# A change to a kernel

A Trainium2 kernel in raw Bass for eight cores. Each change is traced through the code before it is run; then its result is given, and at the end why.

## The inputs

From the reference program:

~~~python
kernel_name = 'mk_recurrent_d1_jaxref_1024_700f85'
~~~

The reference program's inputs, by name, type and shape, before any split over the cores:

~~~text
L0_attn_hidden_states: float32 [16, 2048, 1024]
L0_attn_Wq: float32 [1024, 1024]
L0_attn_Wk: float32 [1024, 1024]
L0_attn_Wv: float32 [1024, 1024]
L0_attn_Wc: float32 [1024, 1024]
L0_attn_terrace_mix: float32 [64]
L0_attn_index_decays: float32 [16, 64]
L0_attn_mega_decays: float32 [16]
L0_ffn_w_gate: int32 [3072, 1024]
L0_ffn_w_up: int32 [3072, 1024]
L0_ffn_w_down: int32 [1024, 3072]
~~~

## The kernel

This version passes the check below. Parts that the changes do not touch are left out, as marked.

~~~python
import numpy as np
import ml_dtypes
import concourse.bass as bass
import concourse.mybir as mybir
from concourse.bass_utils import run_bass_kernel_spmd
F32 = mybir.dt.float32
BF16 = mybir.dt.bfloat16
I32 = mybir.dt.int32
U8 = mybir.dt.uint8
AF = mybir.ActivationFunctionType
ALU = mybir.AluOpType
AXX = mybir.AxisListType.X
bf = ml_dtypes.bfloat16
NB, L, D, H, DH, SEG, R, NCH, FF = 2, 2048, 1024, 16, 64, 64, 32, 16, 3072
EPS_LN = 1e-5
EPS_W = 1e-5
NEG = -1e30
LN2 = 0.6931471805599453
C_TANH = 1.0 / 254.0
C_OUT = 0.5 / 127.0 ** 3
NHC = 24
PERM = [15 - j // 2 if j % 2 == 0 else j // 2 for j in range(16)]
POS = {c: j for j, c in enumerate(PERM)}
UNITS = [(0, 0, "W", 0, 0), (1, 1, "H", 15, 0), (2, 2, "H", 1, 0), (3, 0, "H", 15, 1), (4, 1, "H", 14, 0),
# ... lines 25 to 29 left out
UNIT_AT = {u[0]: u for u in UNITS}
PIECES = [u for u in UNITS if u[2] != "T"]
NPC = len(PIECES)
PIDX = {(k, c, a): x for x, (h, sl, k, c, a) in enumerate(PIECES)}
G_END = (PIDX[("H", 3, 0)] + 1, NPC)
CW = 576
def pcs_table():
    out = []
    for pos in range(16):
        c = PERM[pos]
        for part, k0, k1 in ((0, 0, min(8, c)), (1, 8, c)):
            for g in range(4):
                if k0 + g < k1:
                    out.append((pos, part, g, k0 // 4, (k1 - k0 - g + 3) // 4, k0 + g))
        if c > 0:
            out.append((pos, 2, (c - 1) % 4, (c - 1) // 4, 0, c - 1))
        out.append((pos, 3, c % 4, c // 4, 1, c))
    return out
PCS = pcs_table()
PCS_END = [max(x for x, u in enumerate(PCS) if u[2] == g) for g in range(4)]
E_OFF = {c: 64 * c * (c - 1) for c in range(16)}
E_LEN = 64 * 16 * 15
def piece_span(c, part):
    return (0, min(1024, 128 * c)) if part == 0 else (1024, 128 * c - 1024)
def vw_table():
    out = []
    for m in range(16):
        out.append((1, m, max(16, 2 * m + 1), 7 + m // 2, 9 + m // 2))
    for m in range(8):
        out.append((0, m, 0 if m == 0 else 2 * m + 1, 17 + m // 2, 23 + m // 4))
    return out
VW = vw_table()
NVW = len(VW)
NVB = 8
NWG = 4
SH = 12
HS_PCS = (31, 32, 34, 35)
HS_PCE, HS_W, HS_WE = 4, 5, 6
HS_KVE = (25, 17)
HS_Y = (28, 20)
HS_YE = (29, 21)
class Chain:
    def __init__(self, eng, sem):
        self.eng, self.sem, self.n = eng, sem, 0
        self.at = (sem, 0)
    def did(self, inst, sem=None, count=0):
        if sem is None:
            self.n += 1
            sem, count = self.sem, self.n
        inst.then_inc(sem, 1)
        self.at = (sem, count)
    def ready(self):
        self.after(self.at)
    def after(self, at):
        if at[1] > 0:
            self.eng.wait_ge(*at)
class K:
    def __init__(self):
# ... lines 88 to 90 left out
        self._alloc_psum()
        names = ["bar", "const", "su_a", "su_v", "su_p", "vself", "aself", "pself",
                 "wv", "wvr", "wst", "wc", "cl", "cs0", "cs1", "cs2", "cs3", "cd0", "cd1", "cd2", "cd3",
                 "st", "mv", "rs", "lnx", "lntr", "lncp", "xns",
# ... lines 95 to 101 left out
        self.sem = {n: nc.alloc_semaphore("s_" + n) for n in names}
    def _declare_io(self):
        nc = self.nc
        t = lambda n, s, d, k: nc.dram_tensor(n, s, d, kind=k).ap()
# ... lines 106 to 136 left out
        self.vD = t("vD", [NB, 8, 128, NCH * 128], BF16, i)
        self.yD = t("yD", [NB, 8, 128, L], BF16, i)
        self.gD = t("gD", [NB, L, D], BF16, i)
    def _alloc_sbuf(self):
        nc = self.nc
        A = lambda n, s, d: nc.alloc_sbuf_tensor(n, s, d).ap()
        self.id_sb = A("id_sb", [128, 128], BF16)
        self.half_sb = A("half_sb", [128, 2], F32)
        self.hm_sb = A("hm_sb", [128, SEG], BF16)
        self.hu_sb = A("hu_sb", [128, 128], BF16)
        self.wm0_sb = A("wm0_sb", [128, 192], BF16)
        self.wm_sb = A("wm_sb", [128, 192], BF16)
        self.zero_sb = A("zero_sb", [128, 128], BF16)
        self.tw_col = A("tw_col", [128, 1], F32)
        self.omt = A("omt", [128, SEG], F32)
        self.eid2 = A("eid2", [128, 2 * H], F32)
        self.T4 = A("T4", [128, H * 128], BF16)
        self.Call = A("Call", [128, 3 * CW], BF16)
        self.nm = [A("nm%d" % i, [128, 48], F32) for i in range(2)]
        self.acc = [A("acc%d" % i, [128, 64], F32) for i in range(2)]
        self.nmin = A("nmin", [128, 8], F32)
        self.diff = [A("diff%d" % i, [128, 24], F32) for i in range(2)]
        self.f = [A("f%d" % i, [128, 24], F32) for i in range(2)]
        self.facc = A("facc", [128, 24], F32)
        self.fr = A("fr", [128, 24], F32)
        self.rr = A("rr", [128, 16], F32)
        self.rt = [A("rt%d" % i, [128, 8], F32) for i in range(2)]
        SIZE = 201472
        pool = A("pool", [128, SIZE], U8)
        views = {BF16: pool.bitcast(BF16), F32: pool.bitcast(F32)}
        width = {BF16: 2, F32: 4}
        self.at = 0
        def carve(n, dt):
            o = self.at // width[dt]
            self.at += n * width[dt]
            assert self.at <= SIZE, (self.at, SIZE)
            return views[dt][:, o:o + n]
        self.at = 16 * 1024
        self.tmr_sb = carve(SEG, F32)
        self.idc_sb = carve(H, F32)
        self.idr_sb = carve(H * SEG, F32)
        self.mdr_sb = carve(H, F32)
        self.pw_sb = carve(128, F32)
        self.bd_sb = carve(128, F32)
        self.lnm = carve(H, F32)
        self.mega = carve(H, F32)
        self.eid1 = carve(H, F32)
        self.sh = carve(H, F32)
        self.d0 = carve(512, F32)
        self.d1 = carve(512, F32)
        self.norm = carve(512, F32)
        self.tpow = [carve(128, F32) for _ in range(2)]
        self.tnrm = carve(128, F32)
        assert self.at <= 40 * 1024
        self.at = 0
        self.xf = [carve(D, F32) for _ in range(8)]
        self.tf = [carve(D, F32) for _ in range(2)]
        self.wc_sb = carve(8 * D, BF16)
        self.at = 40 * 1024
        self.wv_sb = carve(8 * D, BF16)
        self.yf = [carve(8 * 512, BF16) for _ in range(2)]
        self.gf = [carve(D, BF16) for _ in range(4)]
        assert self.at <= 84736
        self.at = 84736
        self.wqk_sb = [carve(2 * D, BF16) for _ in range(8)]
        x_at = self.at
        self.xin = [carve(D, F32) for _ in range(6)]
        self.xn = carve(8 * L, BF16)
        self.q_st = [carve(L // 2, BF16) for _ in range(2)]
        self.qt_st = [carve(L // 2, BF16) for _ in range(2)]
        self.k_st = [carve(L // 2, BF16) for _ in range(2)]
        self.kt_st = [carve(L // 2, BF16) for _ in range(2)]
        self.v_st = [carve(D, BF16) for _ in range(3)]
        self.bn = carve(4 * 12, F32)
        self.mv = [carve(8, F32) for _ in range(2)]
        self.rstd = [carve(4, F32) for _ in range(2)]
        self.nmr = [carve(4, F32) for _ in range(2)]
        self.xt = [carve(D, BF16) for _ in range(1)]
        self.at = 80 * 1024
        self.xt.append(carve(D, BF16))
        self.at = 0
        self.qd = [carve(L, BF16) for _ in range(2)]
        self.kd = [carve(L, BF16) for _ in range(2)]
        self.qtd = [carve(L, BF16) for _ in range(2)]
        self.kt = [carve(L, BF16) for _ in range(2)]
        self.v = [carve(L, BF16) for _ in range(2)]
        self.E = carve(E_LEN + 384, BF16)
        self.Ew = carve(16 * 256, BF16)
        self.Ews = [carve(1024, BF16) for _ in range(2)]
        assert self.at <= 85 * 1024
        self.EwT = carve(6 * 768, BF16)
        self.pcs_sb = carve(512, BF16)
        self.w2 = carve(1024, BF16)
        self.vwb = [carve(1024, BF16) for _ in range(NVB)]
        self.kv_sb = [carve(512, BF16) for _ in range(2)]
        self.y_st = [carve(512, BF16) for _ in range(2)]
        assert self.at <= x_at
        self.at = x_at
        self.xb = carve(8 * 512, BF16)
        self.wgu = [carve(2048, BF16) for _ in range(NWG)]
        self.wd = carve(NHC * 512, BF16)
        self.h = carve(NHC * 512, BF16)
        self.th = [carve(512, F32) for _ in range(2)]
        self.t2 = carve(512, F32)
        self.ag = carve(512, F32)
        self.g_st = [carve(512, BF16) for _ in range(2)]
    def _alloc_psum(self):
        nc = self.nc
        P = lambda n, s, d: nc.alloc_psum_tensor(n, s, d).ap()
        self.ps_s = P("ps_s", [128, 2048], F32)
        self.ps_xy = P("ps_xy", [128, 1024], F32)
        self.ps_pm = P("ps_pm", [128, 1024], F32)
        self.ps_x, self.ps_y = self.ps_xy[:, 0:512], self.ps_xy[:, 512:1024]
        self.ps_p, self.ps_m = self.ps_pm[:, 0:512], self.ps_pm[:, 512:1024]
        self.slot = [self.ps_s[:, 0:1024], self.ps_s[:, 1024:2048]]
        self.ps_mb = self.ps_m.bitcast(BF16)
        self.ps_pb = self.ps_p.bitcast(BF16)
        self.ring = (self.slot[0], self.slot[1], self.ps_p)
    def barrier(self, e, k):
        e.drain().then_inc(self.sem["bar"], 1)
        e.wait_ge(self.sem["bar"], 5 * (k + 1))
    def build(self):
        with self.nc.Block() as blk:
            @blk.tensor
            def _(t):
                self.pe_program(t)
            @blk.vector
            def _(v):
                self.dve_program(v)
            @blk.scalar
            def _(s):
                self.act_program(s)
            @blk.gpsimd
            def _(g):
                self.pool_program(g)
            @blk.sync
            def _(sy):
                self.sp_program(sy)
        return self.nc
    def wtile(self, kk):
        return (kk // 2) * 512 + (kk % 2) * 192
    def dup(self, t):
        return t.unsqueeze(2).broadcast_to([128, t.shape[1], 2])
    def pool_program(self, g):
        s = self.sem
        g.memset(self.zero_sb, 0.0).then_inc(s["su_p"], 1)
        g.memset(self.Call, 0.0).then_inc(s["su_p"], 1)
        g.wait_ge(s["x3"], 16)
        for p in range(8):
            if p == 1:
                g.wait_ge(s["x5"], 16)
            if p >= 2:
                g.wait_ge(s["lnx"], 4 + p)
            g.dma_start(out=self.wqk_sb[p], in_=self.wqkT[p]).then_inc(s["wp%d" % p], 16)
        g.wait_ge(s["lnx"], NCH)
        g.dma_start(out=self.wv_sb, in_=self.wvT).then_inc(s["wv"], 16)
        for b in range(NB):
            if b > 0:
                self.pool_out(g, b - 1)
            g.wait_ge(s["lntr"], NCH * (b + 1))
            for par in range(2):
                g.memset(self.Ews[par], 0.0)
            g.memset(self.Ew, 0.0).then_inc(s["su_p"], 1)
            g.wait_ge(s["su_p"], 3 + b)
            self.barrier(g, 2 * b)
            self.pool_main(g, b)
            self.barrier(g, 2 * b + 1)
        self.pool_out(g, NB - 1)
    def pool_out(self, g, b):
        s = self.sem
        for lc in range(NCH):
            it = b * NCH + lc
            g.wait_ge(s["sx"], it + 1)
            g.wait_ge(s["fx%d" % (lc % 8)], 16 * (2 * b + lc // 8 + 1))
            g.tensor_tensor(out=self.xf[lc % 8], in0=self.tf[lc % 2], in1=self.xf[lc % 8],
                            op=ALU.add).then_inc(s["xo"], 1)
    def pool_gu(self, g, u):
        s = self.sem
        if u >= NWG:
            g.wait_ge(s["gu"], 2 * (u - NWG + 1))
            g.wait_ge(s["cs%d" % (u % NWG)], 16 * (u // NWG))
        g.dma_start(out=self.wgu[u % NWG], in_=self.wguT[u]).then_inc(s["lc%d" % (u % NWG)], 16)
    def pool_wd(self, g, dh):
        s = self.sem
        for q in range(4):
            if dh == 1:
                if q < 3:
                    g.wait_ge(s["wf"], q + 1)
                else:
                    g.wait_ge(s["dn"], 4)
                g.wait_ge(s["cd%d" % q], 16)
            g.dma_start(out=self.wd[:, 3072 * q:3072 * q + 3072].rearrange("p (u m) -> p u m", u=6),
                        in_=self.wdT[6 * q:6 * q + 6, :, 512 * dh:512 * dh + 512].rearrange("u p m -> p u m")
                        ).then_inc(s["pd%d" % q], 16)
    def pool_main(self, g, b):
        s = self.sem
        if b == 0:
            for u in range(NWG - 1):
                self.pool_gu(g, u)
            self.pool_wd(g, 0)
        for i in range(17):
            n = b * H + i
            for hs in range(32):
                kind, u, part = self.ffn_part(16 * i + hs // 2 - SH)
                if b == 0 and hs % 2 == 0:
                    if kind == "gu" and part == 1 and u + NWG - 1 < NHC:
                        self.pool_gu(g, u + NWG - 1)
                    if kind == "dn" and u == 3 and part == 1:
                        self.pool_wd(g, 1)
                if i < 16 and hs in (20, 22):
                    self.pool_ews(g, b, n, (hs - 20) // 2)
                if i > 0 and hs in (1, 3):
                    self.pool_ews(g, b, n - 1, 2 + hs // 2)
                if i == 16 and hs == 4:
                    g.wait_ge(s["pcs"], 4 * H * (b + 1))
                    g.dma_start(out=self.wc_sb.rearrange("p (c m) -> p c m", c=8),
                                in_=self.wcT).then_inc(s["wc"], 16)
                self.pool_ffn(g, b, i, hs)
    def ewt_at(self, n, q):
        return 768 * (q + 4 * (n % 2) if q < 2 else q)
    def pool_ews(self, g, b, n, q):
        s = self.sem
        gq = 4 * n + q
        g.wait_ge(s["rt"], 2 * n + q // 2 + 1)
        if gq - 2 >= 4 * b * H:
            g.wait_ge(s["ewt"], gq - 1)
        g.tensor_tensor(
            out=self.Ews[q % 2].rearrange("p (c m) -> p c m", c=4)[:, :, 64:256],
            in0=self.Ew[:, 1024 * q:1024 * q + 1024].rearrange("p (c m) -> p c m", c=4)[:, :, 64:256],
            in1=self.rt[q // 2][:, 4 * (q % 2):4 * (q % 2) + 4].unsqueeze(2).broadcast_to([128, 4, 192]),
            op=ALU.mult).then_inc(s["ews"], 1)
    def pool_ffn(self, g, b, i, hs):
        s = self.sem
        o = self.dn_done(i, hs)
        if o is None:
            return
        blk = o // 8
        O = 32 * b + o
        tc, dh = o % 4, (o % 8) // 4
        t0 = 512 * blk + 128 * tc
        g.wait_ge(s["g"], O + 1)
        g.dma_start(out=self.gD[b, t0:t0 + 128, 512 * dh:512 * dh + 512],
                    in_=self.g_st[o % 2]).then_inc(s["go%d" % (o % 2)], 16)
    def ffn_part(self, p):
        if p < 0 or p >= 256:
            return ("no", 0, 0)
        blk, G, q = p // 64, (p // 16 % 4) * 4 + p % 16 // 4, p % 4
        if G < 12:
            return ("gu", blk * NHC + 2 * G + q // 2, q % 2)
        return ("dn", blk * 8 + 2 * (G - 12) + q // 2, q % 2)
    def dn_done(self, i, hs):
        kind, u, part = self.ffn_part(i * 16 + hs // 2 - 1 - SH)
        return u if hs % 2 == 0 and kind == "dn" and part == 1 else None
    def sp_program(self, sy):
        s = self.sem
        for dst, src in ((self.id_sb, self.c_id), (self.tmr_sb, self.tm_row)):
            sy.dma_start(out=dst, in_=src).then_inc(s["const"], 16)
        for lc in range(6):
            self.sp_x(sy, 0, lc)
        for b in range(NB):
            if b == 0:
                self.sp_late(sy)
                self.sp_xn(sy, 0, 0)
            else:
                self.sp_out(sy, b - 1)
                sy.wait_ge(s["s"], NCH * b)
                sy.dma_start(out=self.wv_sb, in_=self.scr_v).then_inc(s["wvr"], 16)
                for p in range(4, 8):
                    self.sp_wqk(sy, p)
            for p in range(16):
                half, w = p // 8, 16 * b + p
                j = p % 2
                cols = slice(1024 * half, 1024 * half + 1024)
                sy.wait_ge(s["qe"], w + 1)
                sy.dma_start(out=self.qD[b, p % 8][:, cols], in_=self.q_st[j]).then_inc(s["sq%d" % j], 16)
                sy.dma_start(out=self.qtD[b, p % 8][:, cols], in_=self.qt_st[j]).then_inc(s["sq%d" % j], 16)
                sy.wait_ge(s["ke"], w + 1)
                sy.dma_start(out=self.kD[b, p % 8][:, cols], in_=self.k_st[j]).then_inc(s["sq%d" % j], 16)
                if p > 0:
                    self.sp_kt(sy, b, p - 1)
                if p in (1, 5, 9):
                    self.sp_xn(sy, b, (p + 3) // 4)
                if b == 0 and p >= 8:
                    sy.wait_ge(s["wp%d" % (p - 8)], 16)
                    sy.dma_start(out=self.scr_qk[p - 8], in_=self.wqk_sb[p - 8]).then_inc(s["wst"], 16)
            if b == 0:
                sy.wait_ge(s["wv"], 16)
# ... lines 424 to 443 left out
            if b == 0:
                sy.wait_ge(s["wst"], 16 * 9)
            self.barrier(sy, 2 * b)
            self.sp_main(sy, b)
            self.barrier(sy, 2 * b + 1)
        self.sp_out(sy, NB - 1)
        for k in range(8):
            sy.wait_ge(s["fo%d" % k], 32 * NB)
    def sp_late(self, sy):
        s = self.sem
        for dst, src in ((self.half_sb, self.c_half), (self.hm_sb, self.c_hm), (self.hu_sb, self.c_hu),
                         (self.wm0_sb, self.c_wm0), (self.wm_sb, self.c_wm), (self.tw_col, self.tm_col),
                         (self.idc_sb, self.idec_c), (self.idr_sb, self.idec_r),
                         (self.mdr_sb, self.mdec_r), (self.pw_sb, self.c_pw), (self.bd_sb, self.c_bd)):
            sy.dma_start(out=dst, in_=src).then_inc(s["cl"], 16)
    def sp_wqk(self, sy, p):
        sy.dma_start(out=self.wqk_sb[p], in_=self.scr_qk[p]).then_inc(self.sem["wr%d" % p], 16)
    def sp_x(self, sy, b, lc):
        s = self.sem
        sy.dma_start(out=self.xin[lc % 6],
                     in_=self.x[b, lc * 128:lc * 128 + 128, :]).then_inc(s["x%d" % (lc % 6)], 16)
    def x_count(self, b, lc):
        return b * len(range(lc % 6, NCH, 6)) + lc // 6 + 1
    def sp_xf(self, sy, b, u):
        s = self.sem
        lc = self.out_chunk(u)
        if u >= 8:
            sy.wait_ge(s["fo%d" % (u % 8)], 16 * (2 * b + u // 8))
        sy.dma_start(out=self.xf[u % 8], in_=self.x[b, lc * 128:lc * 128 + 128, :]).then_inc(s["fx%d" % (u % 8)], 16)
    def sp_gf(self, sy, b, u):
        s = self.sem
        lc = self.out_chunk(u)
        if u >= 4:
            sy.wait_ge(s["sx"], b * NCH + u - 3)
        if u == 4:
            for j in range(2):
                sy.wait_ge(s["go%d" % j], 16 * 16 * (b + 1))
        sy.dma_start(out=self.gf[u % 4], in_=self.gD[b, lc * 128:lc * 128 + 128, :]).then_inc(s["fg%d" % (u % 4)], 16)
    def out_chunk(self, u):
        return (u + 8) % 16
    def sp_yf(self, sy, b, k):
        s = self.sem
        q = (k + 2) % 4
        if k >= 2:
            sy.wait_ge(s["s"], b * NCH + 4 * (k - 1))
        if k == 2:
            sy.wait_ge(s["yo0"], 32 * (b + 1) * H)
        sy.dma_start(out=self.yf[k % 2].rearrange("p (c m) -> p c m", c=8),
                     in_=self.yD[b].rearrange("c p m -> p c m")[:, :, 512 * q:512 * q + 512]
                     ).then_inc(s["fy%d" % (k % 2)], 16)
# ... lines 494 to 510 left out
    def v_count(self, b, n, j):
        return b * len(range(j, NCH, 3)) + len(range(j, n, 3))
    def sp_xn(self, sy, b, q):
        s = self.sem
        sy.wait_ge(s["lncp"], b * NCH + 4 * q + 4)
        sy.dma_start(out=self.xnD[b, q].rearrange("p (c m) -> p c m", c=8),
                     in_=self.xn.rearrange("p (c m) -> p c m", c=8)[:, :, 512 * q:512 * q + 512]
                     ).then_inc(s["xns"], 16)
    def sp_kt(self, sy, b, p):
        s = self.sem
        sy.wait_ge(s["kte"], 16 * b + p + 1)
        cols = slice(1024 * (p // 8), 1024 * (p // 8) + 1024)
        sy.dma_start(out=self.ktD[b, p % 8][:, cols], in_=self.kt_st[p % 2]).then_inc(s["skt%d" % (p % 2)], 16)
    def sp_main(self, sy, b):
# ... lines 525 to 529 left out
        for i in range(17):
# ... lines 531 to 534 left out
            for c in range(NCH):
# ... lines 536 to 552 left out
                    sy.wait_ge(s["gu"], 2 * 4 * NHC * (b + 1))
                    for lc in range(6):
                        self.sp_x(sy, b + 1, lc)
                if i == 16 and c == 7:
                    sy.wait_ge(s["ewt"], 4 * H * (b + 1))
                    for j in range(2):
                        sy.wait_ge(s["go%d" % j], 16 * (16 * b + 12))
                    for u in range(4):
                        self.sp_gf(sy, b, u)
                if i == 16 and c == 11:
                    sy.wait_ge(s["yo1"], 32 * H * (b + 1))
                    for k in range(2):
                        self.sp_yf(sy, b, k)
    def sp_cast(self, sy, kind, u, part):
        s = self.sem
        if kind == "gu" and part == 1 and u < NHC:
            sy.wait_ge(s["lc%d" % (u % NWG)], 16 * (u // NWG + 1))
            sy.dma_start(out=self.scr_gu[u], in_=self.wgu[u % NWG]).then_inc(s["cs%d" % (u % NWG)], 16)
            if 4 <= u < 8:
                self.sp_wds(sy, u - 4, 0)
        if kind == "dn" and part == 0 and 4 <= u < 8:
            self.sp_wds(sy, u - 4, 1)
    def sp_wds(self, sy, q, dh):
        s = self.sem
        sy.wait_ge(s["pd%d" % q], 16 * (dh + 1))
        sy.dma_start(out=self.scr_wd[dh, :, 6 * q:6 * q + 6, :],
                     in_=self.wd[:, 3072 * q:3072 * q + 3072].rearrange("p (u m) -> p u m", u=6)
                     ).then_inc(s["cd%d" % q], 16)
    def sp_heads(self, sy, b, i):
        s = self.sem
        n = b * H + i
        j = i % 2
        if i >= 2:
            sy.wait_ge(s["S"], NPC * (n - 1))
        p, r0 = i // 2, 64 * (i % 2)
        for half in range(2):
            sy.dma_start(out=self.qd[j][64 * half:64 * half + 64, :],
                         in_=self.qD[b, p, r0:r0 + 64, :]).then_inc(s["ld%d" % j], 16)
            sy.dma_start(out=self.kd[j][64 * half:64 * half + 64, :],
                         in_=self.kD[b, p, r0:r0 + 64, :]).then_inc(s["ld%d" % j], 16)
    def sp_qt(self, sy, b, i):
        s = self.sem
        n = b * H + i
        j = i % 2
        p, r0 = i // 2, 64 * (i % 2)
        if i >= 2:
            sy.wait_ge(s["y"], 2 * (n - 1))
        for half in range(2):
            sy.dma_start(out=self.qtd[j][64 * half:64 * half + 64, :],
                         in_=self.qtD[b, p, r0:r0 + 64, :]).then_inc(s["lt%d" % j], 16)
        if i % 2 == 0:
            if i >= 4:
                sy.wait_ge(s["y"], 2 * (n - 2))
            sy.dma_start(out=self.kt[p % 2], in_=self.ktD[b, p]).then_inc(s["lk%d" % (p % 2)], 16)
            sy.dma_start(out=self.v[p % 2], in_=self.vD[b, p]).then_inc(s["lk%d" % (p % 2)], 16)
    def sp_gu(self, sy, b, u):
        s = self.sem
        U = 4 * NHC * b + u
        if U >= NWG:
            sy.wait_ge(s["gu"], 2 * (U - NWG + 1))
        if NHC <= U < NHC + NWG:
            sy.wait_ge(s["cs%d" % (U % NWG)], 16 * (NHC // NWG))
        sy.dma_start(out=self.wgu[U % NWG], in_=self.scr_gu[u % NHC]).then_inc(s["lw%d" % (U % NWG)], 16)
    def sp_block(self, sy, b, blk, after=None):
        s = self.sem
        if after is not None:
            sy.wait_ge(s["gu"], 2 * (4 * NHC * b + after + 1))
        sy.dma_start(out=self.xb, in_=self.xnD[b, blk]).then_inc(s["xb"], 16)
        if blk == 0 and b > 0:
            self.sp_wd(sy, b, 0, 0)
    def sp_wd(self, sy, b, blk, dh):
        s = self.sem
        B = 4 * b + blk
        for q in range(4):
            if dh == 0:
                if blk > 0 and q == 0:
                    sy.wait_ge(s["dn"], 8 * B)
            elif q < 3:
                sy.wait_ge(s["wf"], 3 * B + q + 1)
            else:
                sy.wait_ge(s["dn"], 8 * B + 4)
            if B == 1 and dh == 0:
                sy.wait_ge(s["cd%d" % q], 32)
            sy.dma_start(out=self.wd[:, 3072 * q:3072 * q + 3072].rearrange("p (u m) -> p u m", u=6),
                         in_=self.scr_wd[dh, :, 6 * q:6 * q + 6, :]).then_inc(s["wd%d" % q], 16)
    def act_program(self, a):
        s = self.sem
        ch = Chain(a, s["aself"])
        self.act_setup(a)
        for b in range(NB):
            if b == 0:
                for lc in range(8):
                    self.act_xt(a, b, lc)
            else:
                for u in range(NCH + 2):
                    if u < NCH and u % 2 == 0:
                        self.act_xt(a, b, u // 2)
                    if u >= 2:
                        self.act_ostore(a, b - 1, u - 2)
            self.act_proj(a, b)
            self.barrier(a, 2 * b)
            self.act_main(a, b)
            self.barrier(a, 2 * b + 1)
        for u in range(NCH):
            self.act_ostore(a, NB - 1, u)
    def act_ostore(self, a, b, u):
        s = self.sem
        lc = self.out_chunk(u)
        a.wait_ge(s["xo"], b * NCH + u + 1)
        a.dma_start(out=self.out[b, lc * 128:lc * 128 + 128, :], in_=self.xf[u % 8]).then_inc(s["fo%d" % (u % 8)], 16)
    def act_xt(self, a, b, lc):
        s = self.sem
        it = b * NCH + lc
        q = lc // 4
        if lc % 4 == 0:
            a.wait_ge(s["mv"], 4 * b + q + 1)
            a.activation(out=self.rstd[q % 2], in_=self.rstd[q % 2], func=AF.Sqrt).then_inc(s["rs"], 1)
        a.wait_ge(s["st"], 4 * b + q + 1)
        if it >= 2:
            a.wait_ge(s["lntr"], it - 1)
        a.activation(out=self.xt[lc % 2], in_=self.xin[lc % 6], func=AF.Identity,
                     scale=self.rstd[q % 2][:, lc % 4:lc % 4 + 1],
                     bias=self.nmr[q % 2][:, lc % 4:lc % 4 + 1]).then_inc(s["lnx"], 1)
        if 1 <= lc < 11:
            a.wait_ge(s["lnx"], it)
            a.dma_start(out=self.xin[(lc + 5) % 6],
                        in_=self.x[b, (lc + 5) * 128:(lc + 5) * 128 + 128, :]).then_inc(s["x%d" % ((lc + 5) % 6)], 16)
    def act_setup(self, a):
        s = self.sem
        a.wait_ge(s["const"], 16 * 2)
        a.activation(out=self.omt, in_=self.tmr_sb, func=AF.Sigmoid, scale=-1.0).then_inc(s["su_a"], 1)
    def act_decays(self, a):
        s = self.sem
        a.wait_ge(s["cl"], 16 * 11)
        a.activation(out=self.tw_col, in_=self.tw_col, func=AF.Sigmoid)
        a.activation(out=self.eid1, in_=self.idc_sb, func=AF.Exp)
        a.activation(out=self.idr_sb, in_=self.idr_sb, func=AF.Exp).then_inc(s["su_a"], 1)
        a.wait_ge(s["su_v"], 1)
        a.activation(out=self.mega, in_=self.lnm, func=AF.Exp).then_inc(s["su_a"], 1)
    def act_tpow(self, a, h):
        s = self.sem
        if h >= 2:
            a.wait_ge(s["su_v"], h)
        a.activation(out=self.tpow[h % 2], in_=self.pw_sb, func=AF.Exp,
                     scale=self.lnm[:, h:h + 1]).then_inc(s["su_a"], 1)
    def act_proj(self, a, b):
        s = self.sem
        for p in range(16):
            j, w = p % 2, 16 * b + p
            if p < 8:
                self.act_xt(a, b, 8 + p)
            a.wait_ge(s["qk"], 48 * b + 2 * p + 2)
            if p >= 2:
                a.wait_ge(s["sq%d" % j], 48 * (w // 2))
            a.activation(out=self.k_st[j], in_=self.unit(b, 2 * p + 1), func=AF.Copy).then_inc(s["ke"], 1)
            if p > 0:
                self.act_kt(a, b, p - 1)
        for lc in range(NCH):
            a.wait_ge(s["qk"], 48 * b + 33 + lc)
            if lc >= 3:
                a.wait_ge(s["sv%d" % (lc % 3)], 16 * self.v_count(b, lc, lc % 3))
            a.activation(out=self.v_st[lc % 3], in_=self.unit(b, 32 + lc), func=AF.Copy).then_inc(s["ve"], 1)
            if lc == 0:
                self.act_kt(a, b, 15)
            if b == 0:
                if lc == 0:
                    self.act_decays(a)
                self.act_tpow(a, lc)
    def act_kt(self, a, b, p):
        s = self.sem
        j, w = p % 2, 16 * b + p
        a.wait_ge(s["kt"], w + 1)
        if p >= 2:
            a.wait_ge(s["skt%d" % j], 16 * (w // 2))
        a.activation(out=self.kt_st[j], in_=self.ps_mb, func=AF.Copy).then_inc(s["kte"], 1)
    def unit(self, b, gi):
        return (self.slot[0], self.slot[1], self.ps_xy)[(gi + (0 if b == 0 else NCH)) % 3]
    def out_unit(self, lc):
        return (self.slot[0], self.slot[1], self.ps_xy)[lc % 3]
    def act_main(self, a, b):
        s = self.sem
        a.wait_ge(s["su_p"], 3 + b)
        for i in range(17):
            n = b * H + i
            for hs in range(32):
                self.act_ffn(a, b, i, hs)
                if i < 16 and hs in (16, 30):
                    self.act_factor(a, n, hs // 30)
                if i > 0:
                    self.act_second(a, n - 1, hs)
                    for jp in range(2):
                        if hs == HS_YE[jp] + 1:
                            self.act_ystore(a, b, n - 1, jp)
                if hs not in UNIT_AT:
                    continue
                h, sl, kind, c, part = UNIT_AT[hs]
                if kind == "T":
                    if c < 2 and i < 16:
                        self.act_ewt(a, n, c)
                    if c >= 2 and i > 0:
                        self.act_ewt(a, n - 1, c)
                elif i < 16:
                    if kind == "W":
                        self.act_window(a, n, c, sl)
                    else:
                        self.act_piece(a, n, c, part, sl)
    def act_window(self, a, n, q, sl):
        s = self.sem
        hp = n % 2
        a.wait_ge(s["mx"], NPC * n + PIDX[("W", q, 0)] + 1)
        if n > 0:
            a.wait_ge(s["pcs"], 4 * (n - 1) + q + 1)
            a.wait_ge(s["ews"], 4 * (n - 1) + q + 1)
        for kk in range(4):
            j = 4 * q + kk
            o = self.wtile(kk)
            inst = a.activation(out=self.Ew[:, 256 * j + 64:256 * j + 256], in_=self.ring[sl][:, o:o + 192],
                                func=AF.Exp, bias=self.nm[hp][:, 32 + j:33 + j],
                                accum_out=self.acc[hp][:, 32 + j:33 + j])
        inst.then_inc(s["ex"], 1)
    def act_piece(self, a, n, c, part, sl):
        s = self.sem
        hp, j = n % 2, 16 * part + POS[c]
        m0, w = piece_span(c, part)
        e0 = E_OFF[c] + m0
        a.wait_ge(s["mx"], NPC * n + PIDX[("H", c, part)] + 1)
        a.activation(out=self.E[:, e0:e0 + w], in_=self.ring[sl][:, 0:w], func=AF.Exp,
                     bias=self.nm[hp][:, j:j + 1], accum_out=self.acc[hp][:, j:j + 1]).then_inc(s["ex"], 1)
    def act_factor(self, a, n, g):
        s = self.sem
        a.wait_ge(s["df"], 2 * n + g + 1)
        if n > 0:
            a.wait_ge(s["C"], 2 * (n - 1) + g + 1)
        a.activation(out=self.f[g], in_=self.diff[g], func=AF.Exp).then_inc(s["fx"], 1)
    def act_ewt(self, a, n, q):
        s = self.sem
        a.wait_ge(s["ewt"], 4 * n + q + 1)
        k = 2 * (n - 1) if q < 2 else 2 * n
        if k > 0:
            a.wait_ge(s["y"], k)
        o = self.ewt_at(n, q)
        a.activation(out=self.EwT[:, o:o + 768], in_=self.ps_pb[:, 0:768],
                     func=AF.Copy).then_inc(s["ewe"], 1)
    def act_second(self, a, m, hs):
        s = self.sem
        if hs == HS_PCE:
            a.wait_ge(s["pcs"], 4 * m + 4)
            if m > 0:
                a.wait_ge(s["w"], m)
            a.activation(out=self.pcs_sb, in_=self.ps_m, func=AF.Copy).then_inc(s["pce"], 1)
        if hs == HS_WE:
            a.wait_ge(s["w"], m + 1)
            if m > 0:
                a.wait_ge(s["vw"], NVW * m)
            a.activation(out=self.w2.rearrange("p (k t) -> p k t", t=2), in_=self.dup(self.ps_m),
                         func=AF.Copy).then_inc(s["we"], 1)
        for jp, end in ((1, 16), (0, 24)):
            if hs == HS_KVE[jp]:
                k = 2 * m + (1 if jp == 1 else 2)
                a.wait_ge(s["kv"], NVW * m + end)
                if m > 0:
                    a.wait_ge(s["y"], k - 2)
                a.activation(out=self.kv_sb[jp], in_=self.ps_m, func=AF.Copy).then_inc(s["kve"], 1)
        for jp in range(2):
            if hs == HS_YE[jp]:
                k = 2 * m + (1 if jp == 1 else 2)
                a.wait_ge(s["y"], k)
                if m > 0:
                    a.wait_ge(s["yo%d" % jp], 32 * m)
                a.activation(out=self.y_st[jp], in_=self.ps_m, func=AF.Copy).then_inc(s["ye"], 1)
    def act_ystore(self, a, b, m, jp):
        s = self.sem
        hh = m % H
        a.wait_ge(s["ye"], 2 * m + (1 if jp == 1 else 2))
        for half in range(2):
            t0 = 1024 * jp + 512 * half
            a.dma_start(out=self.yD[b, hh // 2, 64 * (hh % 2):64 * (hh % 2) + 64, t0:t0 + 512],
                        in_=self.y_st[jp][64 * half:64 * half + 64, :]).then_inc(s["yo%d" % jp], 16)
    def act_ffn(self, a, b, i, hs):
        s = self.sem
        if hs % 2 == 0:
            kind, u, part = self.ffn_part(16 * i + hs // 2 - SH)
            if kind == "gu" and part == 1:
                U = 4 * NHC * b + u
                a.wait_ge(s["gu"], 2 * U + 1)
                if U >= 2:
                    a.wait_ge(s["a"], 2 * (U - 2) + 1)
                a.activation(out=self.th[U % 2], in_=self.ps_x, func=AF.Tanh, scale=C_TANH).then_inc(s["th"], 1)
        o = self.dn_done(i, hs)
        if o is not None:
            O = 32 * b + o
            a.wait_ge(s["dn"], O + 1)
            if O > 0:
                a.wait_ge(s["g"], O)
            a.activation(out=self.t2, in_=(self.ps_x if o % 2 == 0 else self.ps_y), func=AF.Tanh,
                         scale=0.5 * C_OUT).then_inc(s["t2"], 1)
    def dve_program(self, v):
        ch = Chain(v, self.sem["vself"])
        for b in range(NB):
            if b == 0:
                for lc in range(4):
                    self.dve_stats(v, ch, b, lc)
                self.dve_rstd(v, ch, b, 0)
                for lc in range(4, 8):
                    self.dve_stats(v, ch, b, lc)
                    self.dve_xn(v, ch, b, lc - 4)
                self.dve_rstd(v, ch, b, 1)
                for lc in range(4, 8):
                    self.dve_xn(v, ch, b, lc)
                for lc in range(8, 12):
                    self.dve_stats(v, ch, b, lc)
                self.dve_rstd(v, ch, b, 2)
            else:
                for lc in range(2):
                    self.dve_stats(v, ch, b, lc)
                nst = 2
                for lc in range(NCH):
                    self.dve_out(v, ch, b - 1, lc)
                    if lc >= 3 and lc % 2 == 1:
                        self.dve_xn(v, ch, b, lc // 2 - 1)
                    if nst < 12 and lc in (0, 1, 2, 4, 6, 8, 9, 10, 12, 15):
                        self.dve_stats(v, ch, b, nst)
                        if nst % 4 == 3:
                            self.dve_rstd(v, ch, b, nst // 4)
                        nst += 1
                self.dve_xn(v, ch, b, 7)
            self.dve_proj(v, ch, b)
            self.barrier(v, 2 * b)
            self.dve_main(v, ch, b)
            self.barrier(v, 2 * b + 1)
        for lc in range(NCH):
            self.dve_out(v, ch, NB - 1, lc)
    def dve_decays(self, v, ch):
        s = self.sem
        def op(inst):
            ch.did(inst)
            ch.ready()
        v.wait_ge(s["cl"], 16 * 11)
        op(v.tensor_scalar(out=self.lnm, in0=self.mdr_sb, scalar1=float(SEG), scalar2=LN2, op0=ALU.mult, op1=ALU.min))
        ch.did(v.tensor_scalar_max(out=self.lnm, in0=self.lnm, scalar1=-3000.0), s["su_v"], 1)
        for par in range(2):
            op(v.memset(self.nm[par], -NEG))
            op(v.memset(self.acc[par], 0.0))
        v.wait_ge(s["su_a"], 3)
        op(v.reduce_sum(out=self.sh, in_=self.idr_sb.rearrange("p (h l) -> p h l", h=H), axis=AXX))
        op(v.tensor_tensor(out=self.eid2.rearrange("p (h t) -> p h t", t=2),
                           in0=self.eid1.unsqueeze(2).broadcast_to([128, H, 2]),
                           in1=self.half_sb.unsqueeze(1).broadcast_to([128, H, 2]), op=ALU.mult))
        d0 = self.d0.rearrange("p (h r) -> p h r", h=H)
        d1 = self.d1.rearrange("p (h r) -> p h r", h=H)
        op(v.tensor_copy(out=d0, in_=self.mega.unsqueeze(2).broadcast_to([128, H, 32])))
        op(v.tensor_copy(out=d1, in_=self.sh.unsqueeze(2).broadcast_to([128, H, 32])))
        op(v.memset(d0[:, :, 0:1], 0.0))
        op(v.memset(d1[:, :, 0:1], 0.0))
        op(v.tensor_tensor_scan(out=self.norm, data0=self.d0, data1=self.d1, initial=0.0, op0=ALU.mult, op1=ALU.add))
        op(v.tensor_scalar_add(out=self.norm, in0=self.norm, scalar1=EPS_W))
        op(v.reciprocal(out=self.norm, in_=self.norm))
    def dve_T4(self, v, ch, h):
        s = self.sem
        v.wait_ge(s["su_a"], 4 + h)
        ch.did(v.tensor_tensor(out=self.tnrm.rearrange("p (j r) -> p j r", j=4),
                               in0=self.bd_sb.rearrange("p (j r) -> p j r", j=4),
                               in1=self.norm[:, 32 * h:32 * h + 32].unsqueeze(1).broadcast_to([128, 4, 32]),
                               op=ALU.mult))
        ch.ready()
        ch.did(v.tensor_tensor(out=self.T4[:, 128 * h:128 * h + 128], in0=self.tpow[h % 2], in1=self.tnrm,
                               op=ALU.mult), s["su_v"], 2 + h)
        ch.ready()
    def dve_stats(self, v, ch, b, lc):
        s = self.sem
        k, q = lc % 4, lc // 4
        mv = self.mv[q % 2]
        v.wait_ge(s["x%d" % (lc % 6)], 16 * self.x_count(b, lc))
        bn = self.bn[:, 12 * k:12 * k + 12]
        ch.ready()
        ch.did(v.bn_stats(out=bn[:, 0:6], in_=self.xin[lc % 6][:, 0:512]))
        ch.did(v.bn_stats(out=bn[:, 6:12], in_=self.xin[lc % 6][:, 512:1024]))
        ch.ready()
        ch.did(v.bn_aggr(out=mv[:, 2 * k:2 * k + 2], in_=bn))
    def dve_rstd(self, v, ch, b, q):
        s = self.sem
        mvv = self.mv[q % 2].rearrange("p (k t) -> p k t", t=2)
        if 4 * b + q >= 2:
            v.wait_ge(s["lnx"], 16 * b + 4 * q - 4)
        ch.ready()
        ch.did(v.tensor_scalar_add(out=self.rstd[q % 2].unsqueeze(2), in0=mvv[:, :, 1:2], scalar1=EPS_LN),
               s["mv"], 4 * b + q + 1)
        v.wait_ge(s["rs"], 4 * b + q + 1)
        ch.did(v.reciprocal(out=self.rstd[q % 2], in_=self.rstd[q % 2]))
        ch.ready()
        ch.did(v.scalar_tensor_tensor(out=self.nmr[q % 2].unsqueeze(2), in0=mvv[:, :, 0:1], scalar=-1.0,
                                      in1=self.rstd[q % 2].unsqueeze(2), op0=ALU.mult, op1=ALU.mult),
               s["st"], 4 * b + q + 1)
    def ln_bank(self, lc):
        return self.ps_mb if lc < 8 and lc % 2 == 1 else self.ps_pb
    def dve_xn(self, v, ch, b, lc):
        s = self.sem
        it = b * NCH + lc
        xnv = self.xn.rearrange("p (c m) -> p c m", c=8)
        v.wait_ge(s["lntr"], it + 1)
        if b > 0 and lc == 0:
            v.wait_ge(s["xns"], 64 * b)
        ch.did(v.tensor_copy(out=xnv[:, :, lc * 128:lc * 128 + 128],
                             in_=self.ln_bank(lc).rearrange("p (c m) -> p c m", c=8)), s["lncp"], it + 1)
    def dve_proj(self, v, ch, b):
        s = self.sem
        for p in range(16):
            j, w = p % 2, 16 * b + p
            if p < 4:
                self.dve_stats(v, ch, b, 12 + p)
            v.wait_ge(s["qk"], 48 * b + 2 * p + 1)
            if p >= 2:
                v.wait_ge(s["sq%d" % j], 48 * (w // 2))
            ps = self.unit(b, 2 * p)
            if p == 0 and b == 0:
                v.wait_ge(s["su_a"], 1)
            ch.did(v.tensor_scalar_mul(out=self.q_st[j], in0=ps, scalar1=0.125))
            ch.did(v.tensor_tensor(out=self.qt_st[j].rearrange("p (r l) -> p r l", l=SEG),
                                   in0=ps.rearrange("p (r l) -> p r l", l=SEG),
                                   in1=self.omt.unsqueeze(1).broadcast_to([128, 16, SEG]), op=ALU.mult),
                   s["qe"], w + 1)
            if p == 3:
                self.dve_rstd(v, ch, b, 3)
            if p < 8:
                self.dve_xn(v, ch, b, 8 + p)
        if b == 0:
            self.dve_decays(v, ch)
            for h in range(H):
                self.dve_T4(v, ch, h)
    def dve_main(self, v, ch, b):
        s = self.sem
        v.wait_ge(s["su_p"], 3 + b)
        for i in range(17):
            n = b * H + i
            m = n - 1
            for hs in range(32):
                self.dve_ffn(v, ch, b, i, hs)
                if i < 16:
                    if hs in (15, 29):
                        self.dve_nmin(v, ch, n, hs // 29)
                    if hs in (18, 31):
                        self.dve_facc(v, ch, n, hs // 31)
                    if hs == 19:
                        self.dve_rr(v, ch, n, 0)
                    if hs == 20:
                        self.dve_fr(v, ch, n, 0)
                if i > 0:
                    if hs == 0:
                        self.dve_rr(v, ch, m, 1)
                    if hs == 1:
                        self.dve_C(v, ch, m, 1)
                if i < 16 and hs in UNIT_AT:
                    h, sl, kind, c, part = UNIT_AT[hs]
                    if kind == "W":
                        self.dve_window(v, ch, n, c, sl)
                    if kind == "H":
                        self.dve_piece(v, ch, n, c, part, sl)
                if i < 16:
                    if hs in (15, 29):
                        self.dve_diff(v, ch, n, hs // 29)
                    if hs in (18, 31):
                        self.dve_Z(v, ch, n, hs // 31)
                    if hs == 19:
                        self.dve_rt(v, ch, n, 0)
                    if hs == 20:
                        self.dve_C(v, ch, n, 0)
                if i > 0:
                    if hs == 0:
                        self.dve_fr(v, ch, m, 1)
                        self.dve_rt(v, ch, m, 1)
                    self.dve_vw(v, ch, m, hs)
    def dve_window(self, v, ch, n, q, sl):
        s = self.sem
        x = PIDX[("W", q, 0)]
        v.wait_ge(s["S"], NPC * n + x + 1)
        ps = self.ring[sl].rearrange("p (k m) -> p k m", k=2)[:, :, 0:384].rearrange("p k (j m) -> p k j m", j=2)
        ch.did(v.tensor_reduce(out=self.nm[n % 2][:, 32 + 4 * q:36 + 4 * q].rearrange("p (k j) -> p k j", k=2),
                               in_=ps, axis=AXX, op=ALU.max, negate=True), s["mx"], NPC * n + x + 1)
        self.at_max = ch.at
    def dve_piece(self, v, ch, n, c, part, sl):
        s = self.sem
        x = PIDX[("H", c, part)]
        j = 16 * part + POS[c]
        m0, w = piece_span(c, part)
        v.wait_ge(s["S"], NPC * n + x + 1)
        ch.did(v.tensor_reduce(out=self.nm[n % 2][:, j:j + 1], in_=self.ring[sl][:, 0:w], axis=AXX, op=ALU.max,
                               negate=True), s["mx"], NPC * n + x + 1)
        self.at_max = ch.at
    def group(self, t, g, k):
        return t.rearrange("p (t j) -> p t j", j=16)[:, 0:k, 8 * g:8 * g + 8]
    def dve_nmin(self, v, ch, n, g):
        ch.after(self.at_max)
        ch.did(v.tensor_reduce(out=self.nmin, in_=self.group(self.nm[n % 2], g, 3).rearrange("p t j -> p j t"),
                               axis=AXX, op=ALU.min))
        self.at_nmin = ch.at
    def dve_diff(self, v, ch, n, g):
        s = self.sem
        ch.after(self.at_nmin)
        if n > 0:
            v.wait_ge(s["fx"], 2 * (n - 1) + g + 1)
        ch.did(v.tensor_tensor(out=self.diff[g].rearrange("p (t j) -> p t j", t=3),
                               in0=self.nmin.unsqueeze(1).broadcast_to([128, 3, 8]),
                               in1=self.group(self.nm[n % 2], g, 3), op=ALU.subtract), s["df"], 2 * n + g + 1)
    def dve_facc(self, v, ch, n, g):
        s = self.sem
        v.wait_ge(s["fx"], 2 * n + g + 1)
        v.wait_ge(s["ex"], NPC * n + G_END[g])
        ch.did(v.tensor_tensor(out=self.facc.rearrange("p (t j) -> p t j", t=3),
                               in0=self.f[g].rearrange("p (t j) -> p t j", t=3),
                               in1=self.group(self.acc[n % 2], g, 3), op=ALU.mult))
        self.at_facc = ch.at
    def dve_Z(self, v, ch, n, g):
        ch.after(self.at_facc)
        ch.did(v.reduce_sum(out=self.acc[n % 2][:, 48 + 8 * g:56 + 8 * g],
                            in_=self.facc.rearrange("p (t j) -> p j t", t=3), axis=AXX))
        self.at_Z = ch.at
    def dve_rr(self, v, ch, n, g):
        ch.after(self.at_Z)
        ch.did(v.reciprocal(out=self.rr.rearrange("p (t j) -> p t j", t=2),
                            in_=self.acc[n % 2].rearrange("p (t j) -> p t j", t=4)[:, 2:4, 8 * g:8 * g + 8]))
        self.at_rr = ch.at
    def dve_rt(self, v, ch, n, g):
        s = self.sem
        ch.after(self.at_rr)
        if n > 0:
            v.wait_ge(s["ews"], 4 * (n - 1) + 2 * g + 2)
        ch.did(v.tensor_scalar_mul(out=self.rt[g], in0=self.rr[:, 0:8], scalar1=self.tw_col), s["rt"], 2 * n + g + 1)
    def dve_fr(self, v, ch, n, g):
        ch.after(self.at_rr)
        ch.did(v.tensor_tensor(out=self.fr.rearrange("p (t j) -> p t j", t=3),
                               in0=self.f[g].rearrange("p (t j) -> p t j", t=3),
                               in1=self.rr[:, 8:16].unsqueeze(1).broadcast_to([128, 3, 8]), op=ALU.mult))
        self.at_fr = ch.at
# ... lines 1086 to 1123 left out
    def dve_ffn(self, v, ch, b, i, hs):
        s = self.sem
        p = i * 16 + hs // 2 - SH
        if hs % 2 == 1:
            kind, u, part = self.ffn_part(p)
            if kind == "gu" and part == 1:
                U = 4 * NHC * b + u
# ... lines 1131 to 1134 left out
        if hs % 2 == 0:
            kind, u, part = self.ffn_part(p - 1)
            if kind == "gu" and part == 1:
                U = 4 * NHC * b + u
# ... lines 1139 to 1145 left out
        if o is not None:
            O = 32 * b + o
            v.wait_ge(s["t2"], O + 1)
            if o >= 2 or b > 0:
                v.wait_ge(s["go%d" % (o % 2)], 16 * (O // 2))
            ch.did(v.scalar_tensor_tensor(out=self.g_st[o % 2], in0=self.t2, scalar=1.0,
                                          in1=(self.ps_x if o % 2 == 0 else self.ps_y), op0=ALU.add, op1=ALU.mult),
                   s["g"], O + 1)
    def dve_out(self, v, ch, b, lc):
        s = self.sem
        it = b * NCH + lc
        v.wait_ge(s["s"], it + 1)
        v.wait_ge(s["fg%d" % (lc % 4)], 16 * (4 * b + lc // 4 + 1))
        if lc >= 2:
            v.wait_ge(s["xo"], it - 1)
        ch.did(v.scalar_tensor_tensor(out=self.tf[lc % 2], in0=self.out_unit(lc), scalar=0.5 * C_OUT,
                                      in1=self.gf[lc % 4], op0=ALU.mult, op1=ALU.mult), s["sx"], it + 1)
    def pe_program(self, t):
        s = self.sem
        t.wait_ge(s["const"], 16 * 2)
        for b in range(NB):
# ... lines 1167 to 1176 left out
            self.pe_proj(t, b)
            self.barrier(t, 2 * b)
            self.pe_main(t, b)
            self.barrier(t, 2 * b + 1)
        t.wait_ge(s["wc"], 16 * NB)
        for lc in range(NCH):
            self.pe_out(t, NB - 1, lc)
    def pe_ln(self, t, b, lc):
        s = self.sem
        it = b * NCH + lc
        t.wait_ge(s["lnx"], it + 1)
        k = it if lc >= 8 else it - 1
        if lc >= 2 and k > 0:
            t.wait_ge(s["lncp"], k)
        for dc in range(8):
            mm = t.matmul(self.ln_bank(lc)[:, dc * 128:dc * 128 + 128], self.xt[lc % 2][:, dc * 128:dc * 128 + 128],
                          self.id_sb, start=True, stop=True, is_transpose=True)
        mm.then_inc(s["lntr"], 1)
# ... lines 1195 to 1209 left out
    def unit_freed(self, t, b, gi):
        s = self.sem
        if gi < 0:
            if b > 0:
                t.wait_ge(s["sx"], b * NCH + gi + 1)
        elif gi >= 32:
            t.wait_ge(s["ve"], b * NCH + gi - 31)
        elif gi % 2 == 0:
            t.wait_ge(s["qe"], 16 * b + gi // 2 + 1)
        else:
            t.wait_ge(s["ke"], 16 * b + gi // 2 + 1)
# ... lines 1221 to 1257 left out
    def pe_kt(self, t, b, p):
        s = self.sem
        w = 16 * b + p
        t.wait_ge(s["ke"], w + 1)
        if p > 0:
            t.wait_ge(s["kte"], w)
        for c in range(8):
            mm = t.matmul(self.ps_mb[:, c * 128:c * 128 + 128],
                          self.k_st[p % 2][:, 128 * c:128 * c + 128], self.id_sb,
                          start=True, stop=True, is_transpose=True)
        mm.then_inc(s["kt"], 1)
# ... lines 1269 to 1301 left out
        before = [u for u in UNITS[:x] if u[1] == sl]
# ... lines 1303 to 1455 left out
    def pe_ffn(self, t, b, i, hs):
# ... lines 1457 to 1461 left out
        if kind == "gu":
            U = 4 * NHC * b + u
# ... lines 1464 to 1483 left out
        O = 32 * b + u
# ... lines 1485 to 1523 left out
def _tiles(w):
    n_out, n_in = w.shape
    return np.ascontiguousarray(w.reshape(n_out, n_in // 128, 128).transpose(2, 1, 0))
# ... lines 1527 to 1550 left out
~~~

## The check

Each version is built for the chip and then run in the instruction-level simulator with its race detector on. The run must end, and the outputs must be finite and agree with the reference within bounds. A version can fail by a data race, a semaphore race, a deadlock, NaN or inf, wrong values, a read of memory that it has not written, or a refusal by the build. The simulator fills memory that was never written with NaN and refuses most reads of bytes that still belong to an earlier tile. The race detector takes semaphore waits and drains, with what follows from them, as order. Queue order serves between TensorE's matmuls and transposes, except in the row-tile case below; on another engine it does not order a compute instruction's write after an earlier compute instruction's read, whatever the distance. It also counts as data races, when nothing orders them, two engines on one PSUM bank and 32-partition quadrant, reads included; two matmuls from different row tiles of one tiling mode into one bank and quadrant; and two Pool instructions in which different Q7 cores both read or both write the same 16 partitions, the cores being counted from each operand's start partition. A wait on an engine's compute instruction covers its earlier compute instructions. Most reads of SBUF or PSUM bytes last written under another tensor's name are refused, padding included.

## Change 1, to the kernel above

~~~diff
--- before.py
+++ after.py
@@ -254,7 +254,7 @@
         self.ring = (self.slot[0], self.slot[1], self.ps_p)
     def barrier(self, e, k):
         e.drain().then_inc(self.sem["bar"], 1)
-        e.wait_ge(self.sem["bar"], 5 * (k + 1))
+        e.wait_ge(self.sem["bar"], 9 * (k // 2) + (5 if k % 2 == 0 else 9))
     def build(self):
         with self.nc.Block() as blk:
             @blk.tensor
@@ -300,7 +300,6 @@
             g.wait_ge(s["su_p"], 3 + b)
             self.barrier(g, 2 * b)
             self.pool_main(g, b)
-            self.barrier(g, 2 * b + 1)
         self.pool_out(g, NB - 1)
     def pool_out(self, g, b):
         s = self.sem
@@ -870,12 +869,13 @@
                     self.dve_out(v, ch, b - 1, lc)
                     if lc >= 3 and lc % 2 == 1:
                         self.dve_xn(v, ch, b, lc // 2 - 1)
+                    if lc == 15:
+                        self.dve_xn(v, ch, b, 7)
                     if nst < 12 and lc in (0, 1, 2, 4, 6, 8, 9, 10, 12, 15):
                         self.dve_stats(v, ch, b, nst)
                         if nst % 4 == 3:
                             self.dve_rstd(v, ch, b, nst // 4)
                         nst += 1
-                self.dve_xn(v, ch, b, 7)
             self.dve_proj(v, ch, b)
             self.barrier(v, 2 * b)
             self.dve_main(v, ch, b)
~~~

### Trace

1. The diff, hunk by hunk.
 - `barrier`: the threshold on semaphore `bar` changes from 5(k+1) to 9*(k//2) plus 5 (even k) or 9 (odd k). For k=0,1,2,3 that is 5, 9, 14, 18.
 - `pool_program`: the Pool call `self.barrier(g, 2 * b + 1)` goes, with its drain, its increment and its wait.
 - `dve_program`, b>0: `dve_xn(v, ch, b, 7)` moves from after the lc loop to inside trip lc=15, before that trip's `dve_stats` and `dve_rstd`. It touches `xn`, `ps_mb`, `lntr`, `lncp`.

2. Counts of `bar`. Barrier 0: five engines, 5. Barrier 1: PE, DVE, ACT, SP, 4 more, 9. Barrier 2: five, 14. Barrier 3: four, 18. The thresholds match the totals.

3. Can Pool's early increment meet another wait? After barrier 0 Pool runs `pool_main(g, 0)`, then, at b=1, `pool_out(g, 0)`, the memsets, and then its drain increments `bar` for barrier 2. The others wait for 9 at barrier 1. If Pool's third-phase increment arrived before all four had passed barrier 1, 9 could be met by 5 + 3 + Pool's 1. So: what holds Pool back? `pool_out` starts with `g.wait_ge(s["sx"], it + 1)`. `sx` is incremented by `dve_out(v, ch, 0, lc)`, which DVE issues only after its wait at barrier 1, bar>=9. So Pool's second increment follows DVE's pass of 9, which needs the four increments. The count at 9 is met by those four only.

4. Is the wait of the other three at 9 ordered with Pool's later increment? Pool's increment only adds above a value already at 9; the wait's set of increments is fixed at 5+4, since no tenth can precede 9. The other engines' barrier-2 increments likewise come after their own pass of 9. For k=2 the wait 14 needs all five: none adds a second time before passing. At k=3, Pool runs `pool_out(g, 1)` and has no further increment. The semaphore closes.

5. Memory that barrier 1 ordered for Pool. Pool's next accesses after `pool_main(g, 0)` are in `pool_out`: write of `xf`, read of `tf`, both behind `sx` and `fx`. `xf` spans bytes 0 to 32767, overlaying `qd`, `kd`, `qtd`, `kt`; `sx` comes after DVE's pass of 9, which covers every engine's drain except Pool's. `fx` orders the x load into `xf`. `Ew` and `Ews` are memset after `lntr` >= 32, far behind.

6. The reverse: others after barrier 1 that touch what Pool used in `pool_main`, now without Pool's drain. Pool's accesses there: `Ews` writes, `Ew` and `rt` reads, DMAs into `wgu`, `wd`, `wc_sb`, stores from `g_st`. Byte positions: `qd`..`v` take 10*4096 = 40960. `E` is (15360+384)*2 = 31488, to 72448; `Ew` 8192, to 80640; `Ews` 4096, to 84736. After the barrier, `wv_sb` is at 40960 to 57344, `yf` to 73728, `gf` 73728 to 81920, and `xt[1]` 81920 to 83968.

7. So `gf` covers `Ew` and the start of `Ews`; `xt[1]` lies in `Ews`. Does anything order these after Pool's last `pool_ews`? `gf` is loaded by `sp_gf` in `sp_main` at i=16, c=7, before barrier 1 anyway, after `sy.wait_ge(s["ewt"], 4 * H * (b + 1))`. `ewt` at 64(b+1) comes from PE transposes, whose inputs `Ews` need `ews`; the `pe_ewt` lines are left out, but SP's early load relied on that wait in place of any barrier. `xt[1]` is written by ACT after barrier 1: SP's drain follows `ewt`, hence after Pool's last `ews`. Closed.

8. The wgu and wd fills on Pool. `wgu`, `wd` and `xb` lie above x_at and overlay `xin`, `xn`, staging. Pool's DMAs are b=0 only and their completions are `lc`/`pd`, waited on by `sp_cast`/`sp_wds` in SP before barrier 1. `gu` is awaited at i=16 before `sp_x` of the next batch.

9. The `g_st` stores: a DMA read of `g_st` issued by Pool. `g_st` is the last carve above x_at; which staging buffer overlays it? From x_at (84736+32768=117504): `xb` 8192, `wgu` 16384, `wd` 24576, `h` 24576, `th` 4096, `t2` 2048, `ag` 2048, so `g_st` at 199424 to 201472. The projection region: `xin` 24576, `xn` 32768, q/qt/k/kt 8*2048 = 16384, `v_st` 6144, to 197376; `bn` 192, `mv` 64, `rstd` 32, `nmr` 32, to 197696; `xt[0]` 2048, to 199744. So `xt[0]` (197696 to 199744) overlaps `g_st[0]`'s first 320 bytes.

10. Who orders ACT's write of `xt[0]` at b=1, lc=0 after the `go0` store? ACT's chain is `mv` >= 5 and `st` >= 5 from DVE, plus `lntr` >= 15. DVE reaches `dve_rstd(1, 0)` after `dve_out` 0 and 1, which wait on `s`, on `fg0`/`fg1`, and on `bar` >= 9. The fg0/fg1 loads in `sp_main` wait only `16 * (16 * b + 12)` on `go`, i.e. 12 of 16 stores per buffer. The full `16 * 16 * (b + 1)` is awaited at u=4, for a later gf. `xo` is first awaited at lc=2; with `lc in (0, 1, ...)` stats 2 and 3 and the rstd come before that.

11. The last store from `g_st[0]` is o=30: p=253, so 16i + hs/2 - 13 = 253, i=16, hs=20, issued by Pool after `g` >= 31. DVE, ACT, PE and SP can drain and reach 9 while Pool still stands before that store. Pool's drain formerly put its issue before ACT's `xt[0]`; no printed wait does now. The Trainium skill on DMA says only the full completion count shows the transfer is done; the removed drain was the only printed link from Pool to ACT here. `pe_program` and `sp_out` are partly left out.

12. The moved `dve_xn`. At lc=15: out 15, xn 6, xn 7, stats 11, rstd 2. xn 7 needs `lntr` 24, hence ACT's chunk 7, which needs `st` 6, given at lc=8 (nst=7). ACT's stores before it need `xo` up to 12, supplied earlier. No cycle with rstd 2, which only chunk 8 needs. `xn` columns 896 to 1023 have the same writer and `lncp` stays in order 23, 24. Closed.

13. Weighing: the counts close, the DVE move closes. What remains is ACT's write of `xt[0]` for batch 1 over bytes 199424 to 199743, which the o=30 store from `g_st[0]` still reads, with no printed order. The forecast is a data race there, with some doubt from the omitted lines.

Verdict before the run: it fails with a data race (chance of passing: 36 in 100).

### Result

The version failed with a data race.

~~~text
RaceCondition: Single-core race (core 0)
WRITE(pool) without proper synchronization with prior op READ(pool) that updates s_go0 to 256, but this WRITE only waited on s_go0 >= 240. The prior op is SDMA packets on SWDGE queue 0 (qPoolDynamic) engines 0,1,2,3,4,5,6,7,8,9,10,11,12,13,14,15 (#72 on engine 0).
Prior Instruction I-33044 :  PL DMACopy out=[dt.bfloat16@gD_set+1835520:[[1024, 128], [1, 512]]] in=[dt.bfloat16@pool_set+99712:[[100736, 128], [1, 512]]] queue=qPoolDynamic mode=Copy oob_is_err=True cce_op=AluOpType.bypass single_packet=False ant_dge_precooked=False  update:S[s_go0]+=16
Current Instruction I-30196 : ACT Activation out=[dt.bfloat16@pool_set+98848:[[100736, 128], [1, 1024]]] in=[dt.float32@pool_set+29376:[[50368, 128], [1, 1024]], dt.float32@pool_set+49416:[[50368, 128], [1, 1]], dt.float32@pool_set+49408:[[50368, 128], [1, 1]], 0] func=ActivationFunctionType.Identity  update:S[s_lnx]++1
~~~

## Trying a fix

Steps 9 to 11 found this fault. I-33044 is the `o=30` store, bringing `s_go0` to 256; I-30196 is ACT's batch 1 write of `xt[0]`, which knows only 240, from `dve_ffn`. ACT needs `go0` at 256 before that write; waiting there keeps Pool out of barrier 1. `g_st[1]` has no overlay.

~~~diff
--- before.py
+++ after.py
@@ -670,4 +670,6 @@
         if it >= 2:
             a.wait_ge(s["lntr"], it - 1)
+        if b > 0 and lc == 0:
+            a.wait_ge(s["go0"], 16 * 16 * b)
         a.activation(out=self.xt[lc % 2], in_=self.xin[lc % 6], func=AF.Identity,
                      scale=self.rstd[q % 2][:, lc % 4:lc % 4 + 1],
~~~

All sixteen batch 0 stores of `g_st[0]` sum to 256, so the wait covers the reported read, and later `xt[0]` writes follow it on ACT. Pool issues the last of them without needing batch 1 work from ACT, so no cycle arises. The next `go0` increment comes only after barrier 2, which ACT must reach. The remaining risk is another access that relied on Pool's drain, likely only in left-out lines. Chance of passing: 88 in 100.

The patched version passed the check.

The pass confirms that 256 on `go0` is the missing order, and the patch cures the fault; it was not run on a chip. It gives up only the freedom of ACT's first batch 1 `xt` write to start before the `o=30` store completes; Pool stays out of barrier 1. The moved `dve_xn` was in both runs, but none tested it alone. The check, which runs the whole version, left-out lines included, reported no other access that had relied on Pool's drain.

## Why change 1 failed

What decides the case is that a wait on a DMA's semaphore does not cover a later store that its count does not include. DVE's highest `go0` wait in batch 0 proves fifteen stores, and SP's wait for all sixteen, in `sp_gf` at u=4, is off ACT's path. Before the change Pool's drain and increment stood between the last store and `xt[0]`. That the checker counted them as covering the store is likely, inferred from the starting kernel's pass.

On a chip. A chip could be harmed (not run): the Trainium skill on DMA says only the full increment shows that a transfer is done, so the store could send overwritten bytes to gD.

The trace in hindsight. The cause was right: steps 9 to 11 decide it, and the patched version passed with the one wait that they call for.

Step 7 is false in "`gf` covers `Ew`": `gf` starts at 73728 and `Ew` at 72448, so `yf` holds its first 1280 bytes. Step 8 is false in "overlay `xin`, `xn`, staging": `xb`, `wgu` and `wd` end at 166656, and staging starts at 174848, under `h`. Step 12 is false in "which only chunk 8 needs": rstd 2 serves chunks 8 to 11.

Step 11 left `pe_program` and `sp_out` open; the message shows that nothing covered 256.

To carry over. When an engine that issues DMA stores is taken out of a barrier, list every later write that shares bytes with its store sources in the overlaid pool, and find, ordered before each such write, on its own engine or through another, what covers the full completion of the last store that reads those bytes, such as a wait whose count includes it.
